# A change to a kernel

A Trainium2 kernel in raw Bass. Each change is traced through the code before it is run; then its result is given, and at the end why.

## The inputs

The reference program's inputs, by name, type and shape:

~~~text
x: float32 [3125, 256]
src: int32 [50000]
dst: int32 [50000]
edge_attr_16: float32 [50000, 16]
edge_attr_3: float32 [50000, 3]
edge_attr_4: float32 [50000, 4]
L0_gnn_W_up0: float32 [64, 64]
L0_gnn_W_up1: float32 [64, 64]
L0_gnn_M1: float32 [16, 64]
L0_gnn_M2: float32 [64, 64]
L0_gnn_M3: float32 [64, 64]
L0_gnn_M4: float32 [64, 256]
L0_gnn_W_lin0: float32 [64, 64]
L0_gnn_W_lin1: float32 [64, 64]
L0_gnn_Wsc0: float32 [64, 64]
L0_gnn_Wsc1: float32 [64, 64]
L0_gnn_Wc0: float32 [64, 5]
L0_gnn_Wc1: float32 [64, 4]
L0_gnn_WB0: float32 [64, 64]
L0_gnn_WB1: float32 [64, 64]
L0_gnn_gamma0: float32 [64]
L0_gnn_beta0: float32 [64]
L0_gnn_gamma1: float32 [64]
L0_ffn_Wr: float32 [256, 8]
L0_ffn_br: float32 [8]
L0_ffn_W1: float32 [8, 256, 256]
L0_ffn_b1: float32 [8, 256]
L0_ffn_g1: float32 [8, 256]
L0_ffn_be1: float32 [8, 256]
L0_ffn_m1: float32 [8, 256]
L0_ffn_v1: float32 [8, 256]
L0_ffn_W2: float32 [8, 256, 256]
L0_ffn_b2: float32 [8, 256]
L0_ffn_g2: float32 [8, 256]
L0_ffn_be2: float32 [8, 256]
L0_ffn_m2: float32 [8, 256]
L0_ffn_v2: float32 [8, 256]
L0_ffn_Wo: float32 [8, 256, 256]
L0_ffn_bo: float32 [8, 256]
L1_gnn_lin_src_w0: float32 [64, 64]
L1_gnn_lin_src_w1: float32 [64, 64]
L1_gnn_lin_dst_w0: float32 [64, 64]
L1_gnn_lin_dst_w1: float32 [64, 64]
L1_gnn_tp1_w00: float32 [64, 64]
L1_gnn_tp1_w11: float32 [64, 64]
L1_gnn_tp1_w01: float32 [64, 64]
L1_gnn_tp1_w10: float32 [64, 64]
L1_gnn_tp2_w00: float32 [64, 64]
L1_gnn_tp2_w11: float32 [64, 64]
L1_gnn_tp2_w01: float32 [64, 64]
L1_gnn_tp2_w10: float32 [64, 64]
L1_gnn_lin_hidden_w0: float32 [64, 64]
L1_gnn_lin_hidden_w1: float32 [64, 64]
L1_gnn_lin_scalar_w: float32 [64, 64]
L1_ffn_Wg: float32 [256, 8]
L1_ffn_bg: float32 [8]
L1_ffn_bias: float32 [8]
L1_ffn_W1: float32 [8, 256, 512]
L1_ffn_b1: float32 [8, 512]
L1_ffn_W2: float32 [8, 512, 256]
L1_ffn_b2: float32 [8, 256]
~~~

## The kernel

This version passes the check below. Parts that the changes do not touch are left out, as marked.

~~~python
from contextlib import ExitStack
import numpy as np
import concourse.bass as bass
from concourse import mybir
F32 = mybir.dt.float32
I32 = mybir.dt.int32
U32 = mybir.dt.uint32
ALU = mybir.AluOpType
ACT = mybir.ActivationFunctionType
AX = mybir.AxisListType.X
N, D, C, E = 3125, 256, 64, 50000
P = 125
NT = N // P
CT = 5
CHUNKS = NT // CT
CN = CT * P
# ... lines 17 to 26 left out
NEXP = 8
H1 = 256
H2 = 512
SPLIT = (0, 375, 625)
# ... lines 31 to 35 left out
class State:
    def __init__(self):
        self.mw, self.mw_from, self.s_mw = {}, {}, {}
# ... lines 39 to 57 left out
class Signals:
    SHARED = {"dve_step", "act_step", "variance", "deviation", "h_ready", "turned", "hT_ready", "h_free",
# ... lines 60 to 63 left out
    def get(self, phase, name):
        if name not in self.SHARED:
            return self.ctx.enter_context(self.nc.semaphore(f"{phase}_{name}"))
# ... lines 67 to 69 left out
def zero_sums(sp, S, layer):
    for a in S.acc[layer]:
        sp.dma_start(a.rearrange("(p t) d -> p t d", t=ACC_ROWS // 128), bc(S.zero[:, :], ACC_ROWS // 128, 1)).then_inc(S.zeroed, 16)
def setup(nc, ctx, I, S):
    def sb(name, shape, dt=F32):
        return ctx.enter_context(nc.sbuf_tensor(name, shape, dt))
    def sem(name):
        return S.signals.get("su", name)
    S.x = sb("x_nodes", [P, NT, D])
    S.ident = sb("ident", [128, 128])
    S.ones = sb("ones", [P, 128])
    S.src = sb("src_idx", [P, ET], I32)
    S.dst = sb("dst_idx", [P, ET], I32)
    S.dstf = sb("dst_float", [P, ET])
    S.put = sb("scatter_idx", [P, ET], I32)
    S.sh0 = sb("edge_sh", [P, ET, 4])
    S.shn = sb("edge_unit", [P, ET, 3])
    S.q = sb("edge_q", [P, ET])
    S.wh = sb("w_hidden", [128, C])
    S.wm = sb("w_main", [128, D])
    S.lsc = sb("w_scalar", [C, C])
    S.wd = sb("w_vector", [128, 2, 128])
    S.before = sb("earlier_mask", [P, P])
    S.dump = sb("dump_row", [P, 1])
    S.zero = sb("zero", [128, D])
    S.bd = sb("up_skip", [128, 2, 2, 128])
    S.x_in, S.zeroed, S.bd_in = sem("x_in"), sem("su_acc_zeroed"), sem("bd_in")
    S.table1 = nc.dram_tensor("table1", (N, D), F32, kind="Internal").ap()
    S.table2 = nc.dram_tensor("table2", (N, T2), F32, kind="Internal").ap()
    S.acc = [[nc.dram_tensor(f"acc{l}_{i}", (ACC_ROWS, D), F32, kind="Internal").ap() for i in range(GT)]
             for l in range(2)]
    with ExitStack() as loc:
        def tb(name, shape, dt=F32):
            return loc.enter_context(nc.sbuf_tensor(name, shape, dt))
# ... lines 104 to 109 left out
        WT = tb("full_T", [C, 4, C])
# ... lines 111 to 120 left out
        with nc.Block() as block:
# ... lines 122 to 194 left out
            def _(pe):
# ... lines 196 to 206 left out
                hT = WT[:, 0:2, :].rearrange("p a b -> p (a b)")
                def pair(i):
                    return WR[:, i:i + 2, :].rearrange("p a b -> p (a b)")
                nc.tensor.matmul(pz[3][:, 0:C], hT, F["t00"], start=True, stop=False)
                nc.tensor.matmul(pz[3][:, 0:C], pair(0), F["t11"], start=False, stop=True)
                nc.tensor.matmul(pz[3][:, C:2 * C], hT, F["t01"], start=True, stop=False)
                nc.tensor.matmul(pz[3][:, C:2 * C], pair(2), F["t10"], start=False, stop=True)
                nc.tensor.matmul(pz[3][:, 2 * C:3 * C], pair(4), F["t11"], start=True, stop=True)
                nc.tensor.matmul(pz[5][:, 0:C], hT, S.lsc[:, :], start=True, stop=True)
# ... lines 216 to 219 left out
        ins = nc.vector.bn_stats(st[:, j, 0:6], x[:, j, :])
    link(ins)
    for j in range(CT):
        ins = nc.vector.bn_aggr(st[:, j, 6:8], st[:, j, 0:6])
# ... lines 224 to 228 left out
        ins = nc.vector.tensor_scalar(h[:, j, :], x[:, j, :], st[:, j, 6:7], st[:, j, 8:9], ALU.subtract, ALU.mult)
# ... lines 230 to 242 left out
        ins = nc.tensor.transpose(pst[:, i // 4, (i % 4) * P:(i % 4 + 1) * P], h[:, j, k * 128:(k + 1) * 128],
                                  ident[0:P, 0:P])
    return ins
def turned(nc, pst, hT):
    for i in range(3):
        n = min(4, 2 * CT - 4 * i) // 2
        o = hT[:, :, 2 * i * P:(2 * i + n) * P].rearrange("p k (j e) -> p j k e", j=n)
        ins = nc.scalar.copy(o, pst[:, i, 0:2 * n * P].rearrange("p (j k e) -> p j k e", j=n, k=2))
    return ins
def linear(nc, hT, w0, w1, pso):
    for j in range(CT):
        for k, w in enumerate((w0, w1)):
            o = (j % 2) * 256 + k * 128
            ins = nc.tensor.matmul(pso[:, j // 2, o:o + 128], hT[:, k, j * P:(j + 1) * P], w, start=True, stop=True)
# ... lines 257 to 260 left out
def first_nodes(nc, ctx, I, S):
    def sem(name):
        return S.signals.get("fn", name)
    with ExitStack() as loc:
        def tb(name, shape, dt=F32):
            return loc.enter_context(nc.sbuf_tensor(name, shape, dt))
        h, st, hT = tb("fn_h", [P, CT, D]), tb("fn_st", [P, CT, 9]), tb("fn_hT", [128, 2, CN])
# ... lines 268 to 273 left out
        s_var, s_std = sem("variance"), sem("deviation")
        s_o, s_oc, s_upc, s_upd, s_upg = sem("out_in_psum"), sem("out_copied"), sem("up_copied"), sem("table"), sem("table_ok")
        with nc.Block() as block:
# ... lines 277 to 295 left out
            def _(pe):
# ... lines 297 to 301 left out
                def out():
# ... lines 303 to 306 left out
                    for j in range(CT):
                        for k in range(2):
                            ins = nc.tensor.matmul(pso[:, j, k * 256:(k + 1) * 256], hT[:, k, j * P:(j + 1) * P],
# ... lines 310 to 318 left out
            def _(act):
                act.sem_inc(s_upg, 1)
                def turned_in():
# ... lines 322 to 324 left out
                    turned(nc, pst, hT).then_inc(s_hT, 1)
# ... lines 326 to 351 left out
def edge_buffers(nc, loc, S, name):
    def tb(n, shape, dt=F32):
        return loc.enter_context(nc.sbuf_tensor(f"{name}_{n}", shape, dt))
# ... lines 355 to 421 left out
def load_expert(sp, S, layer, e):
    for to, fr in zip(S.mw[layer], S.mw_from[layer]):
        sp.dma_start(to[:, bass.ds(e, 1), :, :].rearrange("p a k h -> p (a k) h"),
                     fr[:, bass.ds(e, 1), :, :].rearrange("p a k h -> p (a k) h")).then_inc(S.s_mw[layer], 16)
# ... lines 426 to 443 left out
        ins = nc.tensor.matmul(pss[:, j // 2, (j % 2) * D:(j % 2 + 1) * D], B.same[e.deep][:, j, :],
                               B.msg[e.deep][:, j, :], start=True, stop=True)
# ... lines 446 to 454 left out
        ins = nc.scalar.copy(B.sum[e.slot][:, 2 * b:2 * b + 2, :],
                             pss[:, b, :].rearrange("p (n d) -> p n d", d=D))
    tell(act, ins, B.own, B.sum_ready, B.sum_ps_free)
def first_edges(nc, ctx, I, S):
    with ExitStack() as loc:
        def tb(name, shape, dt=F32):
            return loc.enter_context(nc.sbuf_tensor(f"e1_{name}", shape, dt))
# ... lines 462 to 483 left out
        rbf_free, s_m, s_r, s_wp, wp_free, w_ready, w_free = (sem(n) for n in (
# ... lines 485 to 491 left out
        with nc.Block() as block:
            @block.sync
            def _(sp):
# ... lines 495 to 500 left out
                with sp.Fori(0, NEXP) as it:
# ... lines 502 to 505 left out
                with sp.Fori(0, G // UNROLL - NEXP) as it:
                    for c in range(UNROLL):
                        rbf_load(sp, Edge(it, NEXP * UNROLL + c))
                        load_row(sp, I, B, Edge(it, NEXP * UNROLL + c))
# ... lines 510 to 513 left out
            def _(pe):
# ... lines 515 to 517 left out
                def mlp1(e):
                    pe.wait_ge(rbf_in[e.slot], 16 * e.use)
                    pe.sem_inc(B.passed, 1)
                    nc.tensor.matmul(ps_m[0][:, 0:HE], M1[:, :, :].rearrange("p a b -> p (a b)"), rbf[e.slot][:, :], start=True, stop=True).then_inc(s_m, 1)
                def mlp(w, i):
                    pe.wait_ge(s_r, 1)
                    pe.sem_inc(s_r, -1)
                    nc.tensor.matmul(ps_m[1][:, 0:HE], w[:, :, :].rearrange("p a b -> p (a b)"), r[i][:, :], start=True, stop=True).then_inc(s_m, 1)
# ... lines 526 to 555 left out
            def _(act):
# ... lines 557 to 559 left out
                def silu(i):
                    act.wait_ge(s_m, 1)
                    act.sem_inc(s_m, -1)
# ... lines 563 to 565 left out
                def tpw(e):
# ... lines 567 to 570 left out
                    for j in range(GT):
                        v = ps_w[:, j // 2, (j % 2) * D:(j % 2 + 1) * D]
                        nc.scalar.activation(w[e.slot][:, j, 0:2 * C], v[:, 0:2 * C], ACT.Copy,
                                             scale=S.sh0[:, bass.ds(e.g * GT + j, 1), 0:1].rearrange("p a b -> p (a b)"))
# ... lines 575 to 682 left out
def last_nodes(nc, ctx, I, S):
    def sem(name):
        return S.signals.get("ln", name)
    with ExitStack() as loc:
        def tb(name, shape, dt=F32):
            return loc.enter_context(nc.sbuf_tensor("ln_" + name, shape, dt))
# ... lines 689 to 692 left out
        hT = [tb(f"hT{i}", [128, 2, CN]) for i in range(2)]
# ... lines 694 to 704 left out
        (s_bz, s_w, s_a4free, s_h, s_t, s_hT, s_A, s_Ac, s_B, s_t2, s_o, s_od, s_link, s_st, s_sq, s_var, s_std, s_cent,
         s_pass) = (sem(n) for n in (
             "bd_zero", "weights", "acc_free", "sum_ready", "turned", "hT_ready", "A_in_psum", "A_ready", "B_ready",
             "B_turned", "out_in_psum", "out_used", "dve_step", "stat_in_psum", "squares_ready", "variance", "deviation",
             "centred", "dma_waits_passed"))
        s_sqv, s_all = sem("vector_squares_ready"), sem("all_added")
        with nc.Block() as block:
# ... lines 712 to 808 left out
            def _(pe):
# ... lines 810 to 815 left out
                def basis_out():
# ... lines 817 to 821 left out
                    linear(nc, hT[1], bd[:, 2, :], bd[:, 3, :], pso).then_inc(s_o, 1)
                pe.wait_ge(s_w, 16 * 11)
                sums_turned()
                linear(nc, hT[0], bd[:, 0, :], bd[:, 1, :], pso).then_inc(s_A, 1)
                with pe.Fori(0, CHUNKS - 1) as c:
# ... lines 827 to 830 left out
                    linear(nc, hT[0], bd[:, 0, :], bd[:, 1, :], pso).then_inc(s_A, 1)
# ... lines 832 to 847 left out
            def _(act):
# ... lines 849 to 859 left out
                copy_turned(hT[0])
                with act.Fori(0, CHUNKS - 1) as c:
                    copy_A()
                    copy_turned(hT[1])
                    copy_turned(hT[0])
                copy_A()
                copy_turned(hT[1])
# ... lines 867 to 874 left out
def mixture(nc, ctx, I, S, layer, out=None):
    pre = f"m{layer}_"
    hid = 2 if layer == 0 else 4
    steps = 2 if layer == 0 else 1
    def sem(name):
        return S.signals.get(pre, name)
    with ExitStack() as loc:
        def tb(name, shape, dt=F32):
            return loc.enter_context(nc.sbuf_tensor(pre + name, shape, dt))
        h, st, hT = tb("h", [P, CT, D]), tb("st", [P, CT, 9]), tb("hT", [128, 2, CN])
        next_hT = tb("next_hT", [128, 2, CN])
        a4 = tb("acc", [P, GT, CT, D]) if layer else None
        hid1 = [tb(f"hid{i}", [128, hid, CN]) for i in range(2)]
        wr, bo = tb("gate_w", [128, 2, NEXP]), tb("out_bias", [NEXP, D])
        br = tb("gate_b", [P, 2, NEXP])
        lg, ex = tb("logits", [P, CT, NEXP]), tb("exps", [P, CT, NEXP])
        m8, i8, i8f = tb("best", [P, CT, 8]), tb("best_i", [P, CT, 8], U32), tb("best_f", [P, CT, 8])
        iota_i, iota = tb("iota_i", [P, NEXP], I32), tb("iota", [P, NEXP])
        s1 = tb("s1", [P, CT, 4])
        wg = tb("weights", [P, NT, NEXP])
        wgn = tb("next_weights", [P, CT, NEXP])
        wT = tb("weights_T", [NEXP, CN])
        psh = loc.enter_context(nc.psum_tensor(pre + "psh", [128, 4, 512], F32))
        pso = loc.enter_context(nc.psum_tensor(pre + "pso", [P, 3, 512], F32))
        pst = loc.enter_context(nc.psum_tensor(pre + "pst", [128, 512], F32))
        psg = pst[0:P, 0:CT * NEXP]
        bn = tb("bn", [128, 5, 2, 16]) if layer == 0 else None
        b1 = None if layer == 0 else tb("b1", [128, 32])
        (s_w, s_in, s_free4, s_var, s_std, s_h, s_t, s_hT, s_g, s_lg, s_ex, s_wg, s_wt, s_wT, s_b, s_bd, s_m, s_ev, s_o, s_od,
         s_hTc, s_link, s_bnv, s_bns, s_aff, s_pass, s_iota, s_x, s_out) = (sem(n) for n in (
             "small_weights", "acc_in", "acc_free", "variance", "deviation", "h_ready", "turned", "hT_ready", "gates_in_psum",
# ... lines 906 to 908 left out
        smalls = [(wr[:, :, :], (I["Wr"] if layer == 0 else I["Wg"]).rearrange("(k p) e -> p k e", p=128)),
                  (bo[:, :], I["bo"] if layer == 0 else I["b2"])]
        if layer == 0:
            smalls += [(br[:, 0, :], I["br"].broadcast_to([P, NEXP])), (bn[:, :, :, :], I["bn"])]
        else:
            smalls += [(br[:, 0, :], I["bg"].broadcast_to([P, NEXP])), (br[:, 1, :], I["bias"].broadcast_to([P, NEXP])), (b1[:, :], I["b1"])]
        with nc.Block() as block:
            @block.sync
            def _(sp):
                for to, fr in smalls:
                    sp.dma_start(to, fr).then_inc(s_w, 16)
                if layer == 0:
                    zero_sums(sp, S, 1)
                    sp.wait_ge(S.zeroed, 16 * 2 * GT)
                if layer:
# ... lines 924 to 934 left out
            def _(pool):
                nc.gpsimd.iota(iota_i[:, :], pattern=[[1, NEXP]], base=0, channel_multiplier=0).then_inc(s_iota, 1)
            @block.vector
            def _(dve):
# ... lines 939 to 943 left out
                if layer == 0:
                    TS(bn[:, 4, :, :], bn[:, 4, :, :], BN_EPS, None, ALU.add).then_inc(s_bnv, 1)
                    dve.wait_ge(s_bns, 1)
                    dve.sem_inc(s_bns, -1)
                    TT(bn[:, 1, :, :], bn[:, 1, :, :], bn[:, 3, :, :], ALU.subtract)
                    link(nc.vector.reciprocal(bn[:, 4, :, :], bn[:, 4, :, :]))
                    link(TT(bn[:, 0, :, :], bn[:, 0, :, :], bn[:, 4, :, :], ALU.mult))
                    link(TT(bn[:, 1, :, :], bn[:, 1, :, :], bn[:, 0, :, :], ALU.mult))
                    link(TT(bn[:, 2, :, :], bn[:, 2, :, :], bn[:, 1, :, :], ALU.add))
# ... lines 953 to 957 left out
                def norm_begin(n):
                    x = S.x[:, bass.ds(n * CT, CT), :]
                    if layer == 0:
# ... lines 961 to 964 left out
                    if layer:
# ... lines 966 to 977 left out
                def gates_begin(n):
                    dve.wait_ge(s_g, 1)
                    dve.sem_inc(s_g, -1)
                    link(TT(lg[:, :, :], psg.rearrange("p (t e) -> p t e", e=NEXP), bc(br[:, 0, :], CT, 1), ALU.add))
                    if layer == 0:
                        link(nc.vector.tensor_reduce(s1[:, :, 0], lg[:, :, :], AX, ALU.max))
                        TT(lg[:, :, :], lg[:, :, :], bc(s1[:, :, 0], NEXP, 2), ALU.subtract).then_inc(s_lg, 1)
# ... lines 985 to 993 left out
                def gates_end(n):
                    weights = wg[:, bass.ds(n * CT, CT), :]
                    dve.wait_ge(s_ex, 1)
                    dve.sem_inc(s_ex, -1)
                    if layer == 0:
                        link(nc.vector.tensor_reduce(s1[:, :, 1], ex[:, :, :], AX, ALU.add))
                        link(nc.vector.reciprocal(s1[:, :, 1], s1[:, :, 1]))
                        link(TT(wgn[:, :, :], ex[:, :, :], bc(s1[:, :, 1], NEXP, 2), ALU.mult))
                    else:
                        link(TS(s1[:, :, 2], s1[:, :, 1], 1.0, None, ALU.add))
                        link(nc.vector.reciprocal(s1[:, :, 2], s1[:, :, 2]))
                        link(TT(s1[:, :, 3], s1[:, :, 2], s1[:, :, 1], ALU.mult))
                        for j in range(CT):
                            TS(wgn[:, j, :], iota[:, :], i8f[:, j, 0:1], s1[:, j, 2:3], ALU.is_equal, ALU.mult)
                            ins = TS(ex[:, j, :], iota[:, :], i8f[:, j, 1:2], s1[:, j, 3:4], ALU.is_equal, ALU.mult)
                        link(ins)
                        link(TT(wgn[:, :, :], wgn[:, :, :], ex[:, :, :], ALU.add))
                    dve.sem_inc(s_wg, 1)
                    nc.vector.tensor_copy(weights, wgn[:, :, :])
                def experts(c, ahead):
                    dve.wait_ge(s_b, 1)
                    dve.sem_inc(s_b, -1)
                    for b in range(3):
                        v, r = banks(pso, b)
                        xk = S.x[:, bass.ds(c * CT + r.start, r.stop - r.start), :]
                        ins = TT(xk, xk, v, ALU.add)
                    link(ins)
                    dve.sem_inc(s_od, 1)
                    for e in range(NEXP):
                        dve.wait_ge(s_o, 1)
                        dve.sem_inc(s_o, -1)
                        for j in range(CT):
                            xk = S.x[:, bass.ds(c * CT + j, 1), :].rearrange("p a d -> p (a d)")
                            weight = wg[:, bass.ds(c * CT + j, 1), e:e + 1].rearrange("p a b -> p (a b)")
                            ins = STT(out=xk, in0=pso[:, j // 2, (j % 2) * D:(j % 2 + 1) * D], scalar=weight,
                                      in1=xk, op0=ALU.mult, op1=ALU.add)
                        link(ins)
                        dve.sem_inc(s_od, 1)
                        if ahead and e == 0:
                            norm_begin(c + 1)
                        elif ahead and e == 1:
                            norm_end(c + 1)
                        elif ahead and e == 5:
                            gates_begin(c + 1)
                        elif ahead and e == 6:
                            gates_end(c + 1)
                    if layer:
                        dve.sem_inc(s_x, 1)
                norm_begin(0)
                norm_end(0)
                gates_begin(0)
                gates_end(0)
                with dve.Fori(0, CHUNKS - 1) as c:
                    experts(c, True)
                experts(CHUNKS - 1, False)
            @block.scalar
            def _(act):
                if layer == 0:
                    act.wait_ge(s_bnv, 1)
                    act.sem_inc(s_bnv, -1)
                    nc.scalar.activation(bn[:, 4, :, :], bn[:, 4, :, :], ACT.Sqrt).then_inc(s_bns, 1)
                    act.wait_ge(s_aff, 1)
                    act.sem_inc(s_aff, -1)
                else:
                    act.wait_ge(s_w, 16 * len(smalls))
                def deviation():
                    root(nc, act, st, s_var, s_std)
                def turned_round(i):
                    act.wait_ge(s_t, 1)
                    act.sem_inc(s_t, -1)
                    n = min(4, 2 * CT - 4 * i) // 2
                    o = next_hT[:, :, 2 * i * P:(2 * i + n) * P].rearrange("p k (j e) -> p j k e", j=n)
                    nc.scalar.copy(o, pst[:, 0:2 * n * P].rearrange("p (j k e) -> p j k e", j=n, k=2)).then_inc(s_hT, 1)
                def exps():
                    act.wait_ge(s_lg, 1)
                    act.sem_inc(s_lg, -1)
                    if layer == 0:
                        nc.scalar.activation(ex[:, :, :], lg[:, :, :], ACT.Exp).then_inc(s_ex, 1)
                    else:
                        nc.scalar.activation(s1[:, :, 1], s1[:, :, 0], ACT.Exp).then_inc(s_ex, 1)
                    nc.scalar.copy(hT[:, :, :], next_hT[:, :, :]).then_inc(s_hTc, 1)
                def weights_round(i):
                    act.wait_ge(s_wt, 1)
# ... lines 1077 to 1117 stand in the diff
            @block.tensor
            def _(pe):
                pe.wait_ge(s_w, 16 * len(smalls))
                pe.wait_ge(S.s_mw[layer], 16 * NEXP * len(S.mw[layer]))
                def hidden(w, e, src, m):
                    for i in range(2):
                        lo, hi = SPLIT[i], SPLIT[i + 1]
                        for k in range(2):
                            ins = nc.tensor.matmul(psh[:, 2 * (m % 2) + i, 0:hi - lo], w[:, e, k, m * 128:(m + 1) * 128],
                                                   src[:, k, lo:hi], start=(k == 0), stop=(k == 1))
                    ins.then_inc(s_m, 1)
                def output(w, e, src):
                    pe.wait_ge(s_od, 1)
                    pe.sem_inc(s_od, -1)
                    for j in range(CT):
                        for k in range(hid):
                            ins = nc.tensor.matmul(pso[:, j // 2, (j % 2) * D:(j % 2 + 1) * D], src[:, k, j * P:(j + 1) * P],
                                                   w[:, e, k, :], start=(k == 0), stop=(k == hid - 1))
                    ins.then_inc(s_o, 1)
                def turn_round(i):
                    if i == 0:
                        pe.wait_ge(s_h, 1)
                        pe.sem_inc(s_h, -1)
                    else:
                        pe.wait_ge(s_hT, 1)
                        pe.sem_inc(s_hT, -1)
                    for b in range(4 * i, min(4 * i + 4, 2 * CT)):
                        ins = nc.tensor.transpose(pst[:, (b % 4) * P:(b % 4 + 1) * P], h[:, b // 2, (b % 2) * 128:(b % 2 + 1) * 128],
                                                  S.ident[0:P, 0:P])
                    ins.then_inc(s_t, 1)
                def logits():
                    pe.wait_ge(s_hT, 1)
                    pe.sem_inc(s_hT, -1)
                    for j in range(CT):
                        for k in range(2):
                            ins = nc.tensor.matmul(psg[:, j * NEXP:(j + 1) * NEXP], next_hT[:, k, j * P:(j + 1) * P], wr[:, k, :],
                                                   start=(k == 0), stop=(k == 1))
                    ins.then_inc(s_g, 1)
                def turn_next(i):
                    if i < 3:
                        turn_round(i)
                    else:
                        logits()
                def turn_weights(i):
                    if i == 0:
                        pe.wait_ge(s_wg, 1)
                        pe.sem_inc(s_wg, -1)
                    else:
                        pe.wait_ge(s_wT, 1)
                        pe.sem_inc(s_wT, -1)
                    for j in (range(4) if i == 0 else (4,)):
                        ins = nc.tensor.transpose(pst[0:NEXP, (j % 4) * P:(j % 4 + 1) * P], wgn[:, j, :], S.ident[0:P, 0:P])
                    ins.then_inc(s_wt, 1)
                def biases():
                    pe.wait_ge(s_wT, 1)
                    pe.sem_inc(s_wT, -1)
                    pe.wait_ge(s_od, 1)
                    pe.sem_inc(s_od, -1)
                    for j in range(CT):
# ... lines 1177 to 1234 stand in the diff
                pe.wait_ge(s_od, 1)
                pe.sem_inc(s_od, -1)
def second_nodes(nc, ctx, I, S):
    def sem(name):
        return S.signals.get("sn", name)
    with ExitStack() as loc:
        def tb(name, shape, dt=F32):
            return loc.enter_context(nc.sbuf_tensor("sn_" + name, shape, dt))
        row = [tb(f"row{i}", [P, CT, T2]) for i in range(2)]
        st, hT = tb("st", [P, CT, 9]), tb("hT", [128, 2, CN])
        pst = loc.enter_context(nc.psum_tensor("sn_pst", [128, 3, 512], F32))
        pso = loc.enter_context(nc.psum_tensor("sn_pso", [P, 3, 512], F32))
        s_link, s_var, s_std, s_h, s_t, s_hT, s_d, s_row, s_tab, s_rowfree = (sem(n) for n in (
            "dve_step", "variance", "deviation", "h_ready", "turned", "hT_ready", "vectors_in_psum", "row_ready", "table",
            "row_free"))
        with nc.Block() as block:
            @block.sync
            def _(sp):
                rows = S.table2.rearrange("(p t) d -> p t d", t=NT)
                def store(c, slot):
                    sp.wait_ge(s_row, 1)
                    sp.sem_inc(s_row, -1)
                    sp.dma_start(rows[:, bass.ds(c * CT, CT), :], row[slot][:, :, :]).then_inc(s_tab, 16)
                    sp.wait_ge(s_tab, 16 * c + 16)
                    sp.sem_inc(s_rowfree, 1)
                with sp.Fori(0, CHUNKS // 2) as it:
                    for slot in range(2):
                        store(it * 2 + slot, slot)
                store(CHUNKS - 1, 0)
            @block.vector
            def _(dve):
                link = linker(dve, s_link)
                dve.sem_inc(s_rowfree, 2)
                def norm(c, slot):
                    x, h = S.x[:, bass.ds(c * CT, CT), :], row[slot][:, :, 0:D]
                    dve.wait_ge(s_rowfree, 1)
                    dve.sem_inc(s_rowfree, -1)
                    link(normalise(nc, dve, link, x, h, st, s_var, s_std))
                    dve.sem_inc(s_h, 1)
                    link(nc.vector.tensor_tensor(x, x, h, ALU.add))
                with dve.Fori(0, CHUNKS // 2) as it:
                    for slot in range(2):
                        norm(it * 2 + slot, slot)
                norm(CHUNKS - 1, 0)
            @block.tensor
            def _(pe):
                def turn_in(slot):
                    pe.wait_ge(s_h, 1)
                    pe.sem_inc(s_h, -1)
                    turn(nc, row[slot], S.ident, pst).then_inc(s_t, 1)
                def out():
                    pe.wait_ge(s_hT, 1)
                    pe.sem_inc(s_hT, -1)
                    for j in range(CT):
                        o = (j % 2) * 256
                        nc.tensor.matmul(pso[:, j // 2, o:o + C], hT[:, 0, j * P:(j + 1) * P], S.wd[:, 0, 0:C], start=True, stop=True)
                        ins = nc.tensor.matmul(pso[:, j // 2, o + C:o + 3 * C], hT[:, 1, j * P:(j + 1) * P], S.wd[:, 1, :],
                                               start=True, stop=True)
                    ins.then_inc(s_d, 1)
                turn_in(0)
                with pe.Fori(0, CHUNKS // 2) as it:
                    for slot in range(2):
                        out()
                        turn_in(1 - slot)
                out()
            @block.scalar
            def _(act):
                def turned_in():
                    act.wait_ge(s_t, 1)
                    act.sem_inc(s_t, -1)
                    turned(nc, pst, hT).then_inc(s_hT, 1)
                def out(slot):
                    act.wait_ge(s_d, 1)
                    act.sem_inc(s_d, -1)
                    for b in range(3):
                        v, r = banks(pso, b)
                        ins = nc.scalar.copy(row[slot][:, r, D:T2], v[:, :, 0:3 * C])
                    ins.then_inc(s_row, 1)
                root(nc, act, st, s_var, s_std)
                turned_in()
# ... lines 1315 to 1320 left out
def second_edges(nc, ctx, I, S):
    with ExitStack() as loc:
        def tb(name, shape, dt=F32):
            return loc.enter_context(nc.sbuf_tensor(f"e2_{name}", shape, dt))
# ... lines 1325 to 1344 left out
        with nc.Block() as block:
            @block.sync
            def _(sp):
                with sp.Fori(0, NEXP) as it:
# ... lines 1349 to 1351 left out
                with sp.Fori(0, G // UNROLL - NEXP) as it:
                    for c in range(UNROLL):
                        load_row(sp, I, B, Edge(it, NEXP * UNROLL + c))
# ... lines 1355 to 1405 left out
            def _(act):
# ... lines 1407 to 1413 left out
                def relu():
                    act.wait_ge(h_ps, 1)
                    act.sem_inc(h_ps, -1)
                    nc.scalar.activation(rl[:, :], p_h[:, 0:GE], ACT.Relu).then_inc(relu_ready, 1)
# ... lines 1418 to 1425 left out
                def exps(e):
                    act.wait_ge(nm_ready, 1)
                    act.sem_inc(nm_ready, -1)
                    nc.scalar.activation(ez[:, :], nm[:, :], ACT.Exp)
                    for j in range(GT):
                        ins = nc.scalar.activation(ex[:, j, :], cs[e.slot][:, j, 3 * C:D], ACT.Exp, bias=nm[:, j:j + 1],
                                                   accum_out=Z[:, j:j + 1])
                    ins.then_inc(e_ready, 1)
                def vectors(e):
                    act.wait_ge(az_ready, 1)
                    act.sem_inc(az_ready, -1)
                    for j in range(GT):
                        ins = nc.scalar.activation(B.msg[e.deep][:, j, C:D], got[e.deep][:, j, C + D:C + T2], ACT.Copy,
                                                   scale=az[:, j:j + 1])
                    tell(act, ins, B.own, vectors_ready, B.got_free)
                def body(it, c, sums=True, ahead=2):
                    exps(Edge(it, c))
                    if ahead > 0:
# ... lines 1444 to 1447 left out
                    if ahead > 1:
# ... lines 1449 to 1451 left out
                    if ahead > 1:
# ... lines 1453 to 1463 left out
                body(0, G - 2, ahead=1)
                body(0, G - 1, ahead=0)
# ... lines 1466 to 1468 left out
            def _(dve):
# ... lines 1470 to 1488 left out
                def body(it, c, more=True, first=False, ahead=2):
# ... lines 1490 to 1496 left out
                    if ahead > 1:
# ... lines 1498 to 1503 left out
                    if ahead > 1:
# ... lines 1505 to 1510 left out
                    if ahead > 1:
                        ins = TT(y, y, prod[:, :, 2, :], ALU.add)
                    link(ins)
                    if ahead > 1:
# ... lines 1515 to 1521 left out
                    if ahead > 0:
# ... lines 1523 to 1539 left out
                body(0, G - 2, more=False, ahead=1)
                body(0, G - 1, more=False, ahead=0)
                target(nc, dve, S, B, Edge(0, G - 1))
def expert_weights(nc, ctx, S, layer, shapes, arrays):
    S.mw[layer] = [ctx.enter_context(nc.sbuf_tensor(f"mw{layer}_{i}", s, F32)) for i, s in enumerate(shapes)]
    S.mw_from[layer] = [a.rearrange("e (k p) h -> p e k h", p=128) for a in arrays]
def program(nc, I, out):
    S = State()
    with ExitStack() as ctx:
        S.signals = Signals(nc, ctx)
        for layer in range(2):
            S.s_mw[layer] = ctx.enter_context(nc.semaphore(f"experts{layer}_in"))
        setup(nc, ctx, I, S)
        with ExitStack() as experts:
            expert_weights(nc, experts, S, 0, [[128, NEXP, 2, H1]] * 3, [I["eW1"], I["eW2"], I["eWo"]])
# ... lines 1555 to 1561 left out
        with ExitStack() as experts:
            expert_weights(nc, experts, S, 1, [[128, NEXP, 2, H2], [128, NEXP, 4, D]], [I["fW1"], I["fW2"]])
# ... lines 1564 to 1571 left out
def kernel(**inputs):
# ... lines 1573 to 1581 left out
    arrays = {
# ... lines 1583 to 1593 left out
        "Wr": planar(a[f0 + "Wr"], 0), "br": a[f0 + "br"].reshape(1, NEXP), "bo": planar(a[f0 + "bo"], 1),
        "bn": np.stack([np.stack([columns(a[f0 + n + s]) for s in "12"], 1) for n in ("g", "b", "be", "m", "v")], 1),
        "eW1": planar(a[f0 + "W1"], 1), "eW2": a[f0 + "W2"], "eWo": planar(a[f0 + "Wo"], 2),
        "Wg": planar(a[f1 + "Wg"], 0), "bg": a[f1 + "bg"].reshape(1, NEXP), "bias": a[f1 + "bias"].reshape(1, NEXP),
        "fW1": planar(a[f1 + "W1"], 1), "b1": columns(a[f1 + "b1"]), "fW2": planar(a[f1 + "W2"], 2),
# ... lines 1599 to 1616 left out
~~~

## The check

Each version is built for the chip and then run in the instruction-level simulator with its race detector on. The run must end, and the outputs must be finite and agree with the reference within bounds. A version can fail by a data race, a semaphore race, a deadlock, NaN or inf, wrong values, a read of memory that it has not written, or a refusal by the build. The simulator fills memory that was never written with NaN and refuses most reads of bytes that still belong to an earlier tile.

## Change 1, to the kernel above

~~~diff
--- before.py
+++ after.py
@@ -1077,41 +1077,50 @@
                     act.sem_inc(s_wt, -1)
                     lo, hi = (0, 4 * P) if i == 0 else (4 * P, CN)
                     nc.scalar.copy(wT[:, lo:hi], pst[0:NEXP, 0:hi - lo]).then_inc(s_wT, 1)
+                def evacuate(e, step, m):
+                    act.wait_ge(s_m, 1)
+                    act.sem_inc(s_m, -1)
+                    for i in range(2):
+                        lo, hi = SPLIT[i], SPLIT[i + 1]
+                        v = psh[:, 2 * (m % 2) + i, 0:hi - lo]
+                        k = e * 2 + m
+                        if layer == 0:
+                            ins = nc.scalar.activation(hid1[step][:, m, lo:hi], v, ACT.Relu, bias=bn[:, 2, step, k:k + 1],
+                                                       scale=bn[:, 0, step, k:k + 1])
+                        else:
+                            ins = nc.scalar.activation(hid1[e % 2][:, m, lo:hi], v, ACT.Relu,
+                                                       bias=b1[:, 4 * e + m:4 * e + m + 1])
+                    ins.then_inc(s_ev, 1)
                 def experts(ahead):
-                    def evacuate(e, step, m):
-                        act.wait_ge(s_m, 1)
-                        act.sem_inc(s_m, -1)
-                        for i in range(2):
-                            lo, hi = SPLIT[i], SPLIT[i + 1]
-                            v = psh[:, 2 * (m % 2) + i, 0:hi - lo]
-                            k = e * 2 + m
-                            if layer == 0:
-                                ins = nc.scalar.activation(hid1[step][:, m, lo:hi], v, ACT.Relu, bias=bn[:, 2, step, k:k + 1],
-                                                           scale=bn[:, 0, step, k:k + 1])
-                            else:
-                                ins = nc.scalar.activation(hid1[e % 2][:, m, lo:hi], v, ACT.Relu,
-                                                           bias=b1[:, 4 * e + m:4 * e + m + 1])
-                        ins.then_inc(s_ev, 1)
                     for e in range(NEXP):
-                        for step in range(steps):
+                        if layer == 0:
+                            evacuate(e, 1, 0)
+                            evacuate(e, 1, 1)
+                        if e + 1 < NEXP:
                             for m in range(hid):
-                                evacuate(e, step, m)
-                                if e == 0 and step == 0 and m == 1:
-                                    weights_round(1)
-                            if ahead and step == 0:
-                                if e == 2:
-                                    deviation()
-                                elif 4 <= e <= 6:
-                                    turned_round(e - 4)
-                                elif e == 7:
-                                    exps()
-                    if ahead:
-                        weights_round(0)
+                                evacuate(e + 1, 0, m)
+                        elif ahead:
+                            evacuate(0, 0, 0)
+                            evacuate(0, 0, 1)
+                            weights_round(0)
+                            weights_round(1)
+                            for m in range(2, hid):
+                                evacuate(0, 0, m)
+                        if ahead:
+                            if e == 1:
+                                deviation()
+                            elif 3 <= e <= 5:
+                                turned_round(e - 3)
+                            elif e == 6:
+                                exps()
                 deviation()
                 for i in range(3):
                     turned_round(i)
                 exps()
                 weights_round(0)
+                weights_round(1)
+                for m in range(hid):
+                    evacuate(0, 0, m)
                 with act.Fori(0, CHUNKS - 1) as c:
                     experts(True)
                 experts(False)
@@ -1177,58 +1186,51 @@
                         ins = nc.tensor.matmul(pso[:, j // 2, (j % 2) * D:(j % 2 + 1) * D], wT[:, j * P:(j + 1) * P], bo[:, :],
                                                start=True, stop=True)
                     ins.then_inc(s_b, 1)
+                def first_step(e, blocks):
+                    for m in blocks:
+                        pe.wait_ge(s_ev, 1)
+                        pe.sem_inc(s_ev, -1)
+                        hidden(S.mw[layer][0], e, hT, m)
                 def experts(ahead):
                     W = S.mw[layer]
-                    pe.wait_ge(s_hTc, 1)
-                    pe.sem_inc(s_hTc, -1)
-                    if layer == 0:
-                        hidden(W[0], 0, hT, 0)
-                        hidden(W[0], 0, hT, 1)
-                        turn_weights(1)
-                        for e in range(NEXP):
+                    for e in range(NEXP):
+                        n = (e + 1) % NEXP
+                        if layer == 0:
                             pe.wait_ge(s_ev, 2)
                             pe.sem_inc(s_ev, -2)
                             hidden(W[1], e, hid1[0], 0)
                             hidden(W[1], e, hid1[0], 1)
-                            if e + 1 < NEXP:
-                                pe.wait_ge(s_ev, 1)
-                                pe.sem_inc(s_ev, -1)
-                                hidden(W[0], e + 1, hT, 0)
-                                pe.wait_ge(s_ev, 1)
-                                pe.sem_inc(s_ev, -1)
-                                hidden(W[0], e + 1, hT, 1)
-                            else:
-                                pe.wait_ge(s_ev, 2)
-                                pe.sem_inc(s_ev, -2)
-                            if e == 0:
-                                biases()
-                            output(W[2], e, hid1[1])
-                            if ahead and 2 <= e <= 5:
-                                turn_next(e - 2)
-                    else:
-                        for e in range(NEXP):
-                            for m in range(hid):
-                                if e or m > 1:
-                                    pe.wait_ge(s_ev, 1)
-                                    pe.sem_inc(s_ev, -1)
-                                hidden(W[0], e, hT, m)
-                                if e == 0 and m == 1:
-                                    turn_weights(1)
-                            if e:
-                                output(W[1], e - 1, hid1[(e - 1) % 2])
-                                if ahead and 3 <= e <= 6:
-                                    turn_next(e - 3)
-                            else:
-                                biases()
-                        pe.wait_ge(s_ev, 2)
-                        pe.sem_inc(s_ev, -2)
-                        output(W[1], NEXP - 1, hid1[(NEXP - 1) % 2])
-                    if ahead:
-                        turn_weights(0)
+                        if e == 0:
+                            biases()
+                        if n or ahead:
+                            if n == 0:
+                                pe.wait_ge(s_hTc, 1)
+                                pe.sem_inc(s_hTc, -1)
+                            first_step(n, range(2))
+                            if e == NEXP - 2:
+                                first_step(n, range(2, hid))
+                        else:
+                            pe.wait_ge(s_ev, 2)
+                            pe.sem_inc(s_ev, -2)
+                        if ahead and n == 0:
+                            turn_weights(0)
+                        output(W[-1], e, hid1[e % 2 if layer else 1])
+                        if ahead and n == 0:
+                            turn_weights(1)
+                        if ahead and 2 <= e <= 5:
+                            turn_next(e - 2)
+                        if (n or ahead) and e != NEXP - 2:
+                            first_step(n, range(2, hid))
                 for i in range(3):
                     turn_round(i)
                 logits()
                 turn_weights(0)
+                turn_weights(1)
+                pe.wait_ge(s_hTc, 1)
+                pe.sem_inc(s_hTc, -1)
+                for m in range(2):
+                    hidden(S.mw[layer][0], 0, hT, m)
+                first_step(0, range(2, hid))
                 with pe.Fori(0, CHUNKS - 1) as c:
                     experts(True)
                 experts(False)
~~~

### Trace

**Step 1. The hunks, in order.**
- Scalar queue, `evacuate`: moved out of `experts` with an unchanged body. It waits `s_m`, reads `psh` banks `2*(m%2)+i`, writes `hid1`, increments `s_ev`.
- Scalar queue, `experts`: trip `e` now drains the second step of `e` (layer 0), then the first step of `e+1`. At `e == 7` with `ahead` it drains the next chunk's `(0, 0, m)` around both `weights_round`s. `deviation`, `turned_round` and `exps` move to e = 1, 3..5 and 6.
- Scalar prologue: adds `weights_round(1)` and `evacuate(0, 0, m)`.
- Tensor queue: new `first_step` (wait `s_ev`, then `hidden` on `hT`). `experts` becomes one loop for both layers, using `n=(e+1)%8`, `s_hTc` at n = 0, `turn_weights(0/1)` at e = 7, and `turn_next` at e = 2..5.
- Tensor prologue: adds `turn_weights(1)`, the `s_hTc` wait and the first hidden blocks.

**Step 2. Layer 0 (hid = 2): does `s_ev` balance?** The prologue issues `hidden(0,hT,0)` and `hidden(0,hT,1)`; `first_step(0, range(2, 2))` is empty. The scalar queue evacuates (0,0,0) and (0,0,1), so `s_ev` = 2.

Trip e = 0 takes 2 and issues the `W[1]` pair. `first_step(1, range(2))` takes one for (0,1,0) and one for (0,1,1). Then `output(W[-1], 0, hid1[1])` runs, both halves of `hid1[1]` being ready. A middle trip repeats this.

In trip 7 with `ahead`, `first_step(0, ...)` takes (7,1,0) and (7,1,1), leaving (0,0,0) and (0,0,1) for the next trip's `wait_ge(s_ev, 2)`. The last chunk takes the else branch and its 2. All increments of `s_ev` come from one strict-FIFO engine, so a wait for 1 is met by the oldest evacuation. The count balances.

**Step 3. Is `hT` overwritten while still being read?** `exps` runs at e = 6, after `evacuate(7, 0, m)` for all m. Each of those waits `s_m`, set by the `hidden(..., 7, hT, m)` that reads `hT`. The tensor queue issues all those blocks at e = 6, including `first_step(n, range(2, hid))` under `if e == NEXP - 2`. So the copy follows the last reader, and chunk c+1 reads only after `pe.wait_ge(s_hTc, 1)`. Closed.

**Step 4. `hid1` reuse.** In layer 0, `evacuate(1,1,0)` writes `hid1[1]` after `s_m` from a matmul issued behind `output(0)`. The Trainium skill's TensorE page says matmuls start and complete in program order, so the output's reads are over. In layer 1, `evacuate(e+1,...)` writes `hid1[(e+1)%2]`, last read by `output(e-1)`, which stands ahead of `hidden(e+1)`. Both hold.

**Step 5. `pst`, `wT` and the weights.** At e = 7 `turn_weights(0)` waits `s_wg` from `gates_end` (vector e = 6), which waits `s_ex` from `exps` (scalar e = 6). `exps` needs `s_lg` from `gates_begin` at vector e = 5, which needs the `logits` at tensor e = 5. For layer 0 no cycle appears here.

`weights_round(0)` feeds `turn_weights(1)` through `s_wT`, and `weights_round(1)` feeds `biases`. The next `turn_round(0)` writes `pst` after `biases` has waited for that last copy. `wT` is rewritten only after transposes that stand behind the previous `biases`. These hold too.

**Step 6. Layer 0: does the turn pipeline meet?** Tensor e = 2 issues `turn_round(0)`, which needs `s_h` and so `deviation` at scalar e = 1. That stands after (1,1,*) and (2,0,*), both fed at tensor e = 1.

Tensor e = 3 issues `first_step(4, range(2))`, `output(3)`, then `turn_round(1)` waiting `s_hT`. Scalar e = 3 drains (3,1,0), (3,1,1), (4,0,0), (4,0,1), all issued ahead of that wait, then runs `turned_round(0)`. This works because hid = 2 leaves nothing for the later `first_step`.

**Step 7. Layer 1 (hid = 4): does it still meet?** Here `first_step(n, range(2, hid))` issues m = 2 and 3 after `turn_next`, except at e = 6. The scalar loop `for m in range(hid): evacuate(e + 1, 0, m)` drains all four blocks before it reaches `turned_round(e - 3)`. Is something needed from behind a blocked wait?

First chunk, with `ahead` true:
- e = 0 and e = 1: the tensor queue has no turn, so it issues blocks (1, 0..3) and (2, 0..3). The scalar queue drains them and runs `deviation` at e = 1.
- e = 2, tensor: `first_step(3,{0,1})`, `output(2)`, `turn_round(0)` waiting `s_h`. The deviation it depends on needs only blocks up to (2,3), already issued. `s_t` = 1; then `first_step(3,{2,3})`.
- e = 2, scalar: drains (3,0,0..3); no turn action.
- e = 3, tensor: `first_step(4,{0,1})`, `output(3)`, then `turn_next(1)`, which is `turn_round(1)`: `pe.wait_ge(s_hT, 1)`.
- e = 3, scalar: drains (4,0,0) and (4,0,1), then `evacuate(4,0,2)`: `act.wait_ge(s_m, 1)`.

The `s_m` increment for (4,2) comes from `first_step(4, range(2, 4))`, which stands after `turn_round(1)` on the tensor queue. The `s_hT` increment comes from `turned_round(0)`, which stands after `evacuate(4,0,3)` on the scalar queue. Each waits for the other.

**Step 8. Can a spare token break the cycle?** `s_hT`: the prologue's three `turned_round`s add 3; `turn_round(1)`, `turn_round(2)` and `logits` take 3. Zero remain. The semaphore is shared by name between phases, but in the printed code of the preceding `second_nodes`, each `turned_in` increment is paired with an `out` wait. The tail of that scalar block is left out and is not guessed at.

`s_m`: each `hidden` adds 1 and each `evacuate` takes 1. After (4,0,1) exactly 20 blocks have been issued and drained, so it is 0. No other printed line adds to either semaphore. TensorE's reorder window does not help: it pulls only LDWEIGHTS ahead, and the matmuls of block (4,2) stay behind the wait.

The removed layer-1 loop ran `for m in range(hid)` completely before `turn_next(e - 3)`, so all of an expert's blocks were out before the wait. The split into two halves removes that.

**Step 9. Remaining places.** The vector queue is stuck behind this too: after e = 3 it waits `s_o` for `output(4)`, which never issues. At e = 6 and e = 7 the layer-1 order would have been sound. Operands, shapes and engines of the moved calls are unchanged, and no buffer grows.

**Step 10. Weighing.** Layer 0 shows no race or miscount, so the run should get through the first mixture. In layer 1, first chunk, at e = 3, the tensor queue holds on `s_hT` and the scalar queue on `s_m`, on every schedule. The forecast is a deadlock.

Verdict before the run: it deadlocks (chance of passing: 3 in 100).

### Result

The version deadlocked.

~~~text
DeadlockException: Deadlock detected!
simulate(): machine quiescent with 5 timeline(s) still parked — deadlock:
  Core 0: PE waits for ACT, ACT waits for PE.
  The program has branches, so an instruction said to be still to come may never run.
  Core 0: PE is stuck at I-7988 (EventSemaphore, just before kernel.py:1154): hT_ready (Sem117) is 0 and must be >= 1. ACT I-7537 (TensorCopy, kernel.py:1066) would add 1, but comes 7 instructions after I-7528, where ACT is stuck; 2 more instructions would add to it.
  Core 0: ACT is stuck at I-7528 (EventSemaphore, just before kernel.py:1091): hidden_in_psum (Sem151) is 0 and must be >= 1. PE I-7814 (Matmult, kernel.py:1135) adds 1 on each pass of its loop, and PE is stuck in that loop at I-7988; 59 more instructions would add to it.
  Core 0: SP is stuck at I-6694 (EventSemaphore, just before kernel.py:682): m1__acc_free (Sem235) is 0 and must be >= 1. DVE I-6945 (EventSemaphore, just before kernel.py:220) adds 1 on each pass of its loop, and DVE is stuck in that loop at I-7116.
  Core 0: DVE is stuck at I-7116 (EventSemaphore, just before kernel.py:1028): out_in_psum (Sem122) is 0 and must be >= 1. PE I-7842 (Matmult, kernel.py:1143) adds 1 on each pass of its loop, and PE is stuck in that loop at I-7988; 15 more instructions would add to it.
  Core 0: PL is stuck at I-8589 (EventSemaphore, just after kernel.py:936): barrier_Pool_Activation_PE_DVE_SP_gather (Sem96) is 0 and must be >= 4. SP I-8586 (Drain) would add 1, but comes 17 instructions after I-6694, where SP is stuck; 3 more instructions would add to it.
~~~

## Trying a fix

Step 7 found it. PE at I-7988, before line 1154, needs hT_ready from line 1066; ACT at I-7528, before line 1091, needs hidden_in_psum from line 1135, behind PE. The repair must issue blocks 2 and 3 before `turn_next`, which keeps the scalar order.

~~~diff
--- before.py
+++ after.py
@@ -1218,8 +1218,8 @@
                         if ahead and n == 0:
                             turn_weights(1)
+                        if (n or ahead) and e != NEXP - 2:
+                            first_step(n, range(2, hid))
                         if ahead and 2 <= e <= 5:
                             turn_next(e - 2)
-                        if (n or ahead) and e != NEXP - 2:
-                            first_step(n, range(2, hid))
                 for i in range(3):
                     turn_round(i)
~~~

At e = 3 to 5 all four blocks of the next expert are issued before the `s_hT` wait, so the scalar queue reaches `turned_round`. The order of `s_ev` takes is unchanged: the first two cover blocks 2 and 3 of `e` before `output(e)`. Layer 0 has an empty second half. No buffer grows. What remains is a hidden fault in later layer-1 trips or at the chunk boundary; the recount there balances. Chance of passing: 91 in 100.

The patched version passed the check.

The run confirms that the new order ends the cycle and that layer 1 completes; the patched version was not run on a chip. The patch cures the fault and keeps the split around `output`. For e = 2..5 it gives up turning before blocks 2 and 3. "The repair must issue blocks 2 and 3 before `turn_next`" holds only for the scalar order as it stands: draining those blocks after `turned_round(e - 3)` would break the cycle too.

## Why change 1 failed

The deciding rule comes from the code: each queue meets its waits in program order. Before the change, the layer-1 loop issued all `hid` blocks of an expert ahead of `turn_next(e - 3)`, so the scalar queue could drain them first. A chip would likely hang too (not run): the Trainium skill's page on debugging hangs lists unsatisfiable semaphore waits as a cause.

The trace in hindsight. The forecast was right, and by the real cause: step 7 decided it.

Step 8 miscounts: "exactly 20 blocks have been issued and drained". Experts 0 to 3 give 16 blocks and expert 4 gives two more, so 18. `s_m` is still 0, as the message says.

Step 8 also says "No other printed line adds to either semaphore". Outside the mixture it had named only `second_nodes`; `first_nodes` prints the same `turned(nc, pst, hT).then_inc(s_hT, 1)`, very likely on `hT_ready`, which `SHARED` lists, though the line that names it there is left out, and `first_edges` prints two matmuls with `.then_inc(s_m, 1)`, very likely on `hidden_in_psum`, each taken again by a `silu`.

Step 8 left the tail of `second_nodes` open. The message's value of 0 for `hT_ready` settles that no spare token remained at the stop. Step 9's account of the vector queue agrees with `out_in_psum` at 0. The pass of the patched version bears out that the layer-1 order after `turn_next` was the fault.

To carry over. When a producer's loop of blocks is split around a wait on another queue, run both in-order queues side by side for each layer's block count. Check that the consumer does not need the later blocks before it raises the semaphore of that wait.
